# A change to a kernel

A Trainium2 kernel in raw Bass for eight cores. Each change is traced through the code before it is run; then its result is given, and at the end why.

## The inputs

From the reference program:

~~~python
kernel_name = 'mk_cond_resid_d2_seqx_r8_5944b1'
~~~

The reference program's inputs, by name, type and shape, before any split over the cores:

~~~text
x: float32 [64, 32, 512]
itok_B_6_15: int32 [64]
itok_B_2_6: int32 [64]
L0_cond_base_weight: float32 [512, 512]
L0_cond_base_bias: float32 [512]
L0_cond_lora_A_w: float32 [32, 16, 512]
L0_cond_lora_B_w: float32 [32, 512, 16]
L1_cond_W_gate: float32 [1376, 512]
L1_cond_W_up: float32 [1376, 512]
L1_cond_W_down: float32 [512, 1376]
L1_cond_A_gate: float32 [1, 16, 16, 512]
L1_cond_B_gate: float32 [1, 16, 1376, 16]
L1_cond_A_up: float32 [1, 16, 16, 512]
L1_cond_B_up: float32 [1, 16, 1376, 16]
L1_cond_A_down: float32 [1, 16, 16, 1376]
L1_cond_B_down: float32 [1, 16, 512, 16]
~~~

## The kernel

This version passes the check below.

~~~python
from contextlib import ExitStack
import concourse.bass as bass
from concourse import mybir
F32 = mybir.dt.float32
F32R = mybir.dt.float32r
U32 = mybir.dt.uint32
ALU = mybir.AluOpType
ACT = mybir.ActivationFunctionType
NCORES = 8
P = 128
SEQ = 32
H = 512
KT = H // P
R = 16
NSEQ = P // R
TOK = NSEQ * SEQ
NQ = 2
QT = TOK // NQ
QS = NSEQ // NQ
F = 1376
J = -(-F // P)
SCALE = 0.5
X_CUTS = ((0, 1), (1, 2), (2, KT))
OUT_CUTS = ((0, 2), (2, 3), (3, KT))
HALVES = (slice(0, H // 2), slice(H // 2, H))
BGU_FIRST = 4
AD_CUTS = ((0, 4), (4, 6), (6, 8), (8, J - 2), (J - 2, J))
WRING = 3
RING = 3
GURING = 3
FOLDED = J - 2
def lora_ffn_program(nc, t, outT):
    ctx = ExitStack()
    with ctx:
        def sb(name, shape, dt=F32):
            return ctx.enter_context(nc.sbuf_tensor(name, shape, dt))
        def bank(name):
            return ctx.enter_context(nc.psum_tensor(name, [P, 512], F32))
        def sem(name):
            return ctx.enter_context(nc.semaphore(name))
        def f32(part):
            return part.bitcast(F32)
        x_raw = sb("x_raw", [P, KT, TOK])
        w0_raw = sb("w0_raw", [P, KT, H])
        ffn_raw = sb("ffn_raw", [P, J, 3, H])
        mask_sb = sb("mask_sb", [P, TOK])[:]
        const_sb = sb("const_sb", [P, P + KT])
        ident_raw, bias_sb = const_sb[:, 0:P], const_sb[:, P:]
        rows_sb = sb("rows_sb", [P, 2, 2], mybir.dt.int32)
        a0_raw = sb("a0_raw", [P, H])
        a_raw = sb("a_raw", [P, 2 * H + J * P])
        agu_rows = a_raw[:, 0:2 * H].rearrange("p (s h) -> p s h", s=2)
        ad_rows = a_raw[:, 2 * H:].rearrange("p (j f) -> p j f", f=P)
        b0_raw = sb("b0_raw", [P, H])
        b_raw = sb("b_raw", [P, J * 2 * P + H])
        bgu_raw = b_raw[:, 0:J * 2 * P].rearrange("p (j s f) -> p j s f", s=2, f=P)
        bd_raw = b_raw[:, J * 2 * P:]
        zeros = sb("zeros", [P, 1])
        tick = sb("tick", [P, 6])
        ident = sb("ident", [P, P], F32R)
        x_hi, x_lo = (sb(f"x_{n}", [P, KT, TOK], F32R) for n in ("hi", "lo"))
        a0T_hi, a0T_lo = (sb(f"a0T_{n}", [P, KT, P], F32R) for n in ("hi", "lo"))
        bw_hi, bw_lo = (sb(f"bw_{n}", [P, H], F32R) for n in ("hi", "lo"))
        agu_hi, agu_lo = (sb(f"agu_{n}", [P, KT, NQ, 2, QS, R], F32R) for n in ("hi", "lo"))
        wgu_hi, wgu_lo = ([sb(f"wgu_{n}{i}", [P, 2, H], F32R) for i in range(WRING)] for n in ("hi", "lo"))
        wd_hi, wd_lo = ([sb(f"wd_{n}{i}", [P, H], F32R) for i in range(RING)] for n in ("hi", "lo"))
        bgu_hi, bgu_lo = ([sb(f"bgu_{n}{i}", [P, 2, P], F32R) for i in range(RING)] for n in ("hi", "lo"))
        ad_first = sb("ad_first", [P, 4, 2 * P], F32R)
        a0T_steps = [part[:].rearrange("p k c -> p (k c)").rearrange("p (j c) -> p j c", j=2) for part in (a0T_hi, a0T_lo)]
        ad_store = [ad_first[:], *a0T_steps, x_hi[:, 1:2], x_hi[:, 2:KT]]
        ad_parts = [store[:, i] for (first, end), store in zip(AD_CUTS, ad_store) for i in range(end - first)]
        x1_parts = sb("x1_parts", [P, KT, 2, TOK], F32R)
        t_raw = sb("t_raw", [P, TOK])
        t_hi, t_lo = (sb(f"t_{n}", [P, TOK], F32R) for n in ("hi", "lo"))
        ranklo_sb = sb("ranklo_sb", [P, NQ, QT])
        ranksum_sb = sb("ranksum_sb", [P, NQ, QT])
        tgu_raw = sb("tgu_raw", [P, 2, TOK])
        tgu_hi, tgu_lo = (sb(f"tgu_{n}", [P, 2, TOK], F32R) for n in ("hi", "lo"))
        silu_sb = [sb(f"silu_sb{i}", [P, TOK]) for i in range(RING)]
        h_raw = [sb(f"h_raw{i}", [P, TOK]) for i in range(RING)]
        h_parts = [sb(f"h_parts{i}", [P, 2, TOK], F32R) for i in range(RING)]
        tpart_raw, tpart_hi, tpart_lo = b0_raw[:, 0:TOK], x_hi[:, 0], x_lo[:, 0]
        fold_sb = b0_raw[0:64, TOK:2 * TOK].rearrange("p (q n) -> p q n", q=NQ)
        out_sb = x_raw
        out_banks = [bank(f"out_bank{m}") for m in range(KT)]
        gu_bank = [bank(f"gu_bank{i}") for i in range(GURING)]
        rank_bank = bank("rank_bank")
        a0T_bank = gu_bank[0]
        aguT_bank = gu_bank[1:3]
        adT_bank = gu_bank
        last_rank_bank = gu_bank[J % GURING]
        def ad_view(n, part):
            first, end = AD_CUTS[n]
            if first >= FOLDED:
                return ad_store[n].rearrange("p j (part c) -> p j part c", part=2)[:, :, part]
            return ad_store[n].rearrange("p j (q part c) -> p j q part c", q=NQ, part=2)[:, :, :, part]
        def adT_tile(n):
            first, end = AD_CUTS[n]
            own = adT_bank[first // 4][:, first % 4 * P:(first % 4 + end - first) * P]
            if first >= FOLDED:
                return own.rearrange("p (j c) -> p j c", c=P)
            return own.rearrange("p (j q c) -> p j q c", j=end - first, q=NQ)
        def out_tile(m):
            return out_banks[m][:, 0:TOK]
        def gu_tile(j, s):
            return gu_bank[j % GURING][:, s * TOK:(s + 1) * TOK]
        def w0_tile(k):
            return wgu_hi[1 + k // 2][:, k % 2], wgu_lo[1 + k // 2][:, k % 2]
        rows_in = sem("rows_in")
        x_in = [sem(f"x_in{i}") for i in range(len(X_CUTS))]
        w0_first_in = [sem(f"w0_first_in{half}") for half in range(2)]
        w0_in = [None] + [sem(f"w0_in{k}") for k in range(1, KT)]
        const_in, mask_in = sem("const_in"), sem("mask_in")
        gate_in, up_in, wd_in = ([sem(f"{n}_in{j}") for j in range(J)] for n in ("gate", "up", "wd"))
        a0_in, b0_in = sem("a0_in"), sem("b0_in")
        agu_in, ad_in = sem("agu_in"), sem("ad_in")
        b_in = [sem(f"b_in{c}") for c in range(2)]
        out_done = sem("out_done")
        gathered = sem("gathered")
        zeroed, row_ready, ident_ready = sem("zeroed"), sem("row_ready"), sem("ident_ready")
        x_hi_ready, x_lo_ready = sem("x_hi_ready"), sem("x_lo_ready")
        w0_hi_ready, w0_lo_ready, w0_used = sem("w0_hi_ready"), sem("w0_lo_ready"), sem("w0_used")
        a0T_done, a0T_hi_ready, a0T_lo_ready = sem("a0T_done"), sem("a0T_hi_ready"), sem("a0T_lo_ready")
        rank0_done, rankd_done = sem("rank0_done"), sem("rankd_done")
        rankd_fold_done, fold_ready, tpart_raw_ready = sem("rankd_fold_done"), sem("fold_ready"), sem("tpart_raw_ready")
        tpart_hi_ready, tpart_lo_ready = sem("tpart_hi_ready"), sem("tpart_lo_ready")
        t_raw_ready, t_hi_ready, t_lo_ready = sem("t_raw_ready"), sem("t_hi_ready"), sem("t_lo_ready")
        bw_hi_ready, bw_lo_ready = sem("bw_hi_ready"), sem("bw_lo_ready")
        l0_done, x1_hi_ready, x1_lo_ready = sem("l0_done"), sem("x1_hi_ready"), sem("x1_lo_ready")
        agu_hi_ready, agu_lo_ready = sem("agu_hi_ready"), sem("agu_lo_ready")
        rankgu_done, ranklo_ready, ranksum_ready = sem("rankgu_done"), sem("ranklo_ready"), sem("ranksum_ready")
        tgu_raw_ready, tgu_hi_ready, tgu_lo_ready = sem("tgu_raw_ready"), sem("tgu_hi_ready"), sem("tgu_lo_ready")
        wgu_hi_ready, wgu_lo_ready, wgu_used = sem("wgu_hi_ready"), sem("wgu_lo_ready"), sem("wgu_used")
        wd_hi_ready, wd_lo_ready = sem("wd_hi_ready"), sem("wd_lo_ready")
        bgu_hi_ready, bgu_lo_ready = sem("bgu_hi_ready"), sem("bgu_lo_ready")
        aguT_done, adT_done = sem("aguT_done"), sem("adT_done")
        ad_hi_ready, ad_lo_ready = sem("ad_hi_ready"), sem("ad_lo_ready")
        gu_done = sem("gu_done")
        silu_ready, h_raw_ready = sem("silu_ready"), sem("h_raw_ready")
        h_hi_ready, h_lo_ready = sem("h_hi_ready"), sem("h_lo_ready")
        down_done, fin_done = sem("down_done"), sem("fin_done")
        out_even_ready, out_odd_ready = sem("out_even_ready"), sem("out_odd_ready")
        block = ctx.enter_context(nc.Block())
        @block.sync
        def _(sp):
            def load_w0(k):
                sp.dma_start(w0_raw[:, k, :], t["w0"][k - 1]).then_inc(w0_in[k], 16)
            sp.dma_start(rows_sb[:], t["rows"]).then_inc(rows_in, 16)
            sp.dma_start(w0_raw[:, 0, HALVES[0]], t["w0_first"][0]).then_inc(w0_first_in[0], 16)
            sp.dma_start(w0_raw[:, 0, HALVES[1]], t["w0_first"][1]).then_inc(w0_first_in[1], 16)
            load_w0(1)
            sp.wait_ge(gathered, 1)
            load_w0(2)
            load_w0(3)
            sp.dma_start(mask_sb, t["mask"]).then_inc(mask_in, 16)
            pieces = [(j, s, arrived[j]) for j in range(J) for s, arrived in enumerate((gate_in, up_in, wd_in))]
            pieces.sort(key=lambda piece: piece[0] + 2 * (piece[1] == 2))
            for n, (j, s, arrived) in enumerate(pieces):
                if n in (0, 2, 4, 7):
                    sp.wait_ge(gathered, {0: 2, 2: 4, 4: 5, 7: 6}[n])
                sp.dma_start(ffn_raw[:, j, s], t["ffn"][j, s]).then_inc(arrived, 16)
            for tiles in OUT_CUTS:
                for m in range(*tiles):
                    sp.wait_ge((out_even_ready, out_odd_ready)[m % 2], m // 2 + 1)
                sp.dma_start(outT[:, slice(*tiles), :], out_sb[:, slice(*tiles), :]).then_inc(out_done, 16)
            sp.wait_ge(out_done, 16 * len(OUT_CUTS))
        @block.gpsimd
        def _(pool):
            def gather(dst, arrived, table, rows):
                nc.gpsimd.indirect_dma_start(dst, None, table, bass.IndirectOffsetOnAxis(rows.bitcast(U32), 0)
                                             ).then_inc(arrived, 16)
            def issued(n):
                nc.gpsimd.memset(tick[:, n:n + 1], 0.0).then_inc(gathered, 1)
            ids0, ids1 = rows_sb[:, 0, 0:1], rows_sb[:, 0, 1:2]
            cut = BGU_FIRST * 2 * P
            pool.wait_ge(row_ready, 1)
            gather(a0_raw[:], a0_in, t["a0"], ids0)
            issued(0)
            gather(a_raw[:, 0:2 * H], agu_in, t["a_gu"], ids1)
            issued(1)
            gather(b0_raw[:], b0_in, t["b0"], ids0)
            issued(2)
            gather(a_raw[:, 2 * H:], ad_in, t["a_d"], ids1)
            issued(3)
            gather(b_raw[:, 0:cut], b_in[0], t["b_first"], ids1)
            issued(4)
            pool.wait_ge(gate_in[1], 16)
            gather(b_raw[:, cut:], b_in[1], t["b_rest"], ids1)
            issued(5)
        @block.scalar
        def _(act):
            for i, cut in enumerate(X_CUTS):
                act.dma_start(x_raw[:, slice(*cut)], t[f"x{i}"]).then_inc(x_in[i], 16)
            act.dma_start(const_sb[:], t["const"]).then_inc(const_in, 16)
            act.wait_ge(zeroed, 1)
            nc.scalar.activation(silu_sb[0][:, 0:1], zeros[:], ACT.Silu)
            def w0_split(k):
                act.wait_ge(w0_in[k], 16)
                nc.scalar.copy(w0_tile(k)[0], w0_raw[:, k, :]).then_inc(w0_hi_ready, 1)
            def wgu_split(j, s):
                act.wait_ge((gate_in, up_in)[s][j], 16)
                if 1 <= j < WRING:
                    act.wait_ge(w0_used, 2 * (j - 1) + s + 1)
                elif j >= WRING:
                    act.wait_ge(wgu_used, 2 * (j - WRING) + s + 1)
                nc.scalar.copy(wgu_hi[j % WRING][:, s], ffn_raw[:, j, s]).then_inc(wgu_hi_ready, 1)
            def bgu_split(j):
                act.wait_ge(b_in[0 if j < BGU_FIRST else 1], 16)
                if j >= RING:
                    act.wait_ge(gu_done, j - RING + 1)
                nc.scalar.copy(bgu_hi[j % RING][:], bgu_raw[:, j]).then_inc(bgu_hi_ready, 1)
            def wd_split(j):
                act.wait_ge(wd_in[j], 16)
                if j >= RING:
                    act.wait_ge(down_done, j - RING + 1)
                nc.scalar.copy(wd_hi[j % RING][:], ffn_raw[:, j, 2]).then_inc(wd_hi_ready, 1)
            def agu_split(s):
                act.wait_ge(aguT_done, s + 1)
                nc.scalar.copy(agu_hi[:, :, :, s].rearrange("p k q c r -> p (k q) (c r)"),
                               aguT_bank[s][:].rearrange("p (k c) -> p k c", c=QS * R)).then_inc(agu_hi_ready, 1)
            def ad_split(n):
                act.wait_ge(adT_done, AD_CUTS[n][0] // 4 + 1)
                nc.scalar.copy(ad_view(n, 0), adT_tile(n)).then_inc(ad_hi_ready, 1)
            def silu(j):
                act.wait_ge(gu_done, j + 1)
                if j >= RING:
                    act.wait_ge(h_raw_ready, j - RING + 1)
                nc.scalar.activation(silu_sb[j % RING][:], gu_tile(j, 0), ACT.Silu).then_inc(silu_ready, 1)
            def h_split(j):
                act.wait_ge(h_raw_ready, j + 1)
                if j >= RING:
                    act.wait_ge(down_done, j - RING + 1)
                nc.scalar.copy(h_parts[j % RING][:, 0], h_raw[j % RING][:]).then_inc(h_hi_ready, 1)
            def t_split(n):
                act.wait_ge(t_raw_ready, n)
                nc.scalar.copy(t_hi[:], t_raw[:]).then_inc(t_hi_ready, 1)
            def x_split(i):
                own = slice(*X_CUTS[i])
                act.wait_ge(x_in[i], 16)
                nc.scalar.copy(x_hi[:, own], x_raw[:, own]).then_inc(x_hi_ready, 1)
            for half, own in enumerate(HALVES):
                act.wait_ge(w0_first_in[half], 16)
                nc.scalar.copy(w0_tile(0)[0][:, own], w0_raw[:, 0, own]).then_inc(w0_hi_ready, 1)
                x_split(half)
            w0_split(1)
            x_split(2)
            act.wait_ge(const_in, 16)
            nc.scalar.copy(ident[:], ident_raw).then_inc(ident_ready, 1)
            w0_split(2)
            act.wait_ge(a0T_done, 1)
            nc.scalar.copy(a0T_hi[:].rearrange("p k c -> p (k c)"), a0T_bank[:]).then_inc(a0T_hi_ready, 1)
            w0_split(3)
            act.wait_ge(b0_in, 16)
            nc.scalar.copy(bw_hi[:], b0_raw[:]).then_inc(bw_hi_ready, 1)
            t_split(1)
            agu_split(0)
            agu_split(1)
            wgu_split(0, 0)
            ad_split(0)
            wgu_split(0, 1)
            for m in range(KT):
                act.wait_ge(l0_done, m + 1)
                nc.scalar.activation(x1_parts[:, m, 0, :], out_tile(m), ACT.Identity,
                                     bias=bias_sb[:, m:m + 1]).then_inc(x1_hi_ready, 1)
            ad_split(1)
            ad_split(2)
            wgu_split(1, 0)
            wgu_split(1, 1)
            ad_split(3)
            ad_split(4)
            bgu_split(0)
            wgu_split(2, 0)
            act.wait_ge(rankgu_done, 1)
            parts = rank_bank[:].rearrange("p (q part n) -> p q part n", q=NQ, part=2)
            nc.scalar.copy(ranklo_sb[:], parts[:, :, 1]).then_inc(ranklo_ready, 1)
            wgu_split(2, 1)
            bgu_split(1)
            for s in range(2):
                act.wait_ge(tgu_raw_ready, s + 1)
                nc.scalar.copy(tgu_hi[:, s], tgu_raw[:, s]).then_inc(tgu_hi_ready, 1)
            bgu_split(2)
            wd_split(0)
            wgu_split(3, 0)
            wgu_split(3, 1)
            for j in range(J):
                if j == J - 1:
                    act.wait_ge(rankd_fold_done, 1)
                    nc.scalar.copy(ranklo_sb[:], parts[:, :, 1]).then_inc(ranklo_ready, 1)
                    act.wait_ge(ranksum_ready, 2)
                    nc.scalar.copy(fold_sb, ranksum_sb[64:128]).then_inc(fold_ready, 1)
                silu(j)
                if j == J - 1:
                    act.wait_ge(tpart_raw_ready, 1)
                    nc.scalar.copy(tpart_hi, tpart_raw).then_inc(tpart_hi_ready, 1)
                if 4 <= j + 3 < J:
                    wgu_split(j + 3, 0)
                h_split(j)
                if 4 <= j + 3 < J:
                    wgu_split(j + 3, 1)
                if j + 3 < J:
                    bgu_split(j + 3)
                if j + 1 < J:
                    wd_split(j + 1)
                if j == J // 2:
                    act.wait_ge(b_in[1], 16)
                    nc.scalar.copy(bw_hi[:], bd_raw).then_inc(bw_hi_ready, 1)
            t_split(2)
            for m in range(0, KT, 2):
                act.wait_ge(fin_done, m + 1)
                nc.scalar.activation(out_sb[:, m, :], out_tile(m), ACT.Identity,
                                     bias=bias_sb[:, m:m + 1]).then_inc(out_even_ready, 1)
        @block.vector
        def _(dve):
            def rest(lo, raw, hi):
                return nc.vector.tensor_tensor(lo, raw, f32(hi), ALU.subtract)
            def w0_rest(k):
                dve.wait_ge(w0_hi_ready, k + 2)
                hi, lo = w0_tile(k)
                rest(lo, w0_raw[:, k, :], hi).then_inc(w0_lo_ready, 1)
            def wgu_rest(j, s):
                dve.wait_ge(wgu_hi_ready, 2 * j + s + 1)
                rest(wgu_lo[j % WRING][:, s], ffn_raw[:, j, s], wgu_hi[j % WRING][:, s]).then_inc(wgu_lo_ready, 1)
            def bgu_rest(j):
                dve.wait_ge(bgu_hi_ready, j + 1)
                rest(bgu_lo[j % RING][:], bgu_raw[:, j], bgu_hi[j % RING][:]).then_inc(bgu_lo_ready, 1)
            def wd_rest(j):
                dve.wait_ge(wd_hi_ready, j + 1)
                rest(wd_lo[j % RING][:], ffn_raw[:, j, 2], wd_hi[j % RING][:]).then_inc(wd_lo_ready, 1)
            def agu_rest(s):
                dve.wait_ge(agu_hi_ready, s + 1)
                hi, lo = (a[:, :, :, s].rearrange("p k q c r -> p (k q) (c r)") for a in (agu_hi, agu_lo))
                rest(lo, aguT_bank[s][:].rearrange("p (k c) -> p k c", c=QS * R), hi).then_inc(agu_lo_ready, 1)
            def ad_rest(n):
                dve.wait_ge(ad_hi_ready, (1, 3, 3, 5, 5)[n])
                hi, lo = (ad_view(n, part) for part in range(2))
                rest(lo, adT_tile(n), hi).then_inc(ad_lo_ready, 1)
            def h_product(j):
                dve.wait_ge(silu_ready, j + 1)
                if j >= RING:
                    dve.wait_ge(h_lo_ready, j - RING + 1)
                nc.vector.tensor_tensor(h_raw[j % RING][:], gu_tile(j, 1), silu_sb[j % RING][:],
                                        ALU.mult).then_inc(h_raw_ready, 1)
            def h_rest(j):
                dve.wait_ge(h_hi_ready, j + 1)
                rest(h_parts[j % RING][:, 1], h_raw[j % RING][:], h_parts[j % RING][:, 0]).then_inc(h_lo_ready, 1)
            def t_rest(n):
                dve.wait_ge(t_hi_ready, n)
                rest(t_lo[:], t_raw[:], t_hi[:]).then_inc(t_lo_ready, 1)
            nc.vector.memset(zeros[:], 0.0).then_inc(zeroed, 1)
            nc.vector.memset(tgu_raw[:], 0.0).then_inc(zeroed, 1)
            dve.wait_ge(rows_in, 16)
            nc.vector.scalar_tensor_tensor(rows_sb[:, 0], rows_sb[:, 0], float(R), rows_sb[:, 1],
                                           ALU.mult, ALU.add).then_inc(row_ready, 1)
            def x_rest(i):
                own = slice(*X_CUTS[i])
                dve.wait_ge(x_hi_ready, i + 1)
                rest(x_lo[:, own], x_raw[:, own], x_hi[:, own]).then_inc(x_lo_ready, 1)
            for half, own in enumerate(HALVES):
                dve.wait_ge(w0_hi_ready, half + 1)
                hi, lo = w0_tile(0)
                rest(lo[:, own], w0_raw[:, 0, own], hi[:, own]).then_inc(w0_lo_ready, 1)
                x_rest(half)
            w0_rest(1)
            x_rest(2)
            w0_rest(2)
            dve.wait_ge(a0T_hi_ready, 1)
            rest(a0T_lo[:].rearrange("p k c -> p (k c)"), a0T_bank[:],
                 a0T_hi[:].rearrange("p k c -> p (k c)")).then_inc(a0T_lo_ready, 1)
            w0_rest(3)
            dve.wait_ge(bw_hi_ready, 1)
            rest(bw_lo[:], b0_raw[:], bw_hi[:]).then_inc(bw_lo_ready, 1)
            dve.wait_ge(rank0_done, 1)
            dve.wait_ge(mask_in, 16)
            nc.vector.tensor_tensor(t_raw[:], rank_bank[:, 0:TOK], mask_sb, ALU.mult).then_inc(t_raw_ready, 1)
            t_rest(1)
            agu_rest(0)
            agu_rest(1)
            wgu_rest(0, 0)
            ad_rest(0)
            wgu_rest(0, 1)
            for m in range(KT):
                dve.wait_ge(x1_hi_ready, m + 1)
                nc.vector.scalar_tensor_tensor(x1_parts[:, m, 1, :], out_tile(m), bias_sb[:, m:m + 1],
                                               f32(x1_parts[:, m, 0, :]), ALU.add,
                                               ALU.subtract).then_inc(x1_lo_ready, 1)
            ad_rest(1)
            ad_rest(2)
            wgu_rest(1, 0)
            wgu_rest(1, 1)
            ad_rest(3)
            ad_rest(4)
            bgu_rest(0)
            wgu_rest(2, 0)
            dve.wait_ge(ranklo_ready, 1)
            parts = rank_bank[:].rearrange("p (q part n) -> p q part n", q=NQ, part=2)
            nc.vector.tensor_tensor(ranksum_sb[:], parts[:, :, 0], ranklo_sb[:], ALU.add).then_inc(ranksum_ready, 1)
            dve.wait_ge(ranksum_ready, 1)
            dve.wait_ge(zeroed, 2)
            for s in range(2):
                for q in range(NQ):
                    rows, own, cols = slice(64 * s, 64 * s + 64), slice(64 * q, 64 * q + 64), slice(QT * q, QT * (q + 1))
                    last = nc.vector.scalar_tensor_tensor(
                        tgu_raw[own, s, cols], ranksum_sb[rows, q], SCALE, mask_sb[rows, QT * s:QT * (s + 1)],
                        ALU.mult, ALU.mult)
                last.then_inc(tgu_raw_ready, 1)
            wgu_rest(2, 1)
            for s in range(2):
                dve.wait_ge(tgu_hi_ready, s + 1)
                rest(tgu_lo[:, s], tgu_raw[:, s], tgu_hi[:, s]).then_inc(tgu_lo_ready, 1)
            bgu_rest(1)
            bgu_rest(2)
            wgu_rest(3, 0)
            for j in range(J):
                if j == J - 1:
                    dve.wait_ge(ranklo_ready, 2)
                    nc.vector.tensor_tensor(ranksum_sb[:], parts[:, :, 0], ranklo_sb[:],
                                            ALU.add).then_inc(ranksum_ready, 1)
                    dve.wait_ge(fold_ready, 1)
                    dve.wait_ge(zeroed, 3)
                    for q in range(NQ):
                        own = tpart_raw[64 * q:64 * (q + 1), q * QT:(q + 1) * QT]
                        last = nc.vector.tensor_tensor(own, ranksum_sb[0:64, q], fold_sb[:, q], ALU.add)
                    last.then_inc(tpart_raw_ready, 1)
                h_product(j)
                if j == 0:
                    wgu_rest(3, 1)
                    wd_rest(0)
                if j == J - 1:
                    dve.wait_ge(tpart_hi_ready, 1)
                    rest(tpart_lo, tpart_raw, tpart_hi).then_inc(tpart_lo_ready, 1)
                if 4 <= j + 3 < J:
                    wgu_rest(j + 3, 0)
                h_rest(j)
                if 4 <= j + 3 < J:
                    wgu_rest(j + 3, 1)
                if j + 3 < J:
                    bgu_rest(j + 3)
                if j + 1 < J:
                    wd_rest(j + 1)
                if j == J // 2:
                    dve.wait_ge(bw_hi_ready, 2)
                    rest(bw_lo[:], bd_raw, bw_hi[:]).then_inc(bw_lo_ready, 1)
                    dve.wait_ge(bw_lo_ready, 1)
                    nc.vector.memset(tpart_raw, 0.0).then_inc(zeroed, 1)
            dve.wait_ge(rankd_done, 1)
            nc.vector.scalar_tensor_tensor(t_raw[:], last_rank_bank[:, 0:TOK], SCALE, mask_sb,
                                           ALU.mult, ALU.mult).then_inc(t_raw_ready, 1)
            t_rest(2)
            for m in range(1, KT, 2):
                dve.wait_ge(fin_done, m + 1)
                nc.vector.tensor_scalar(out_sb[:, m, :], out_tile(m), bias_sb[:, m:m + 1], None,
                                        ALU.add).then_inc(out_odd_ready, 1)
        @block.tensor
        def _(pe):
            def mm(out, w, v, start=False, stop=False):
                return nc.tensor.matmul(out, w, v, start=start, stop=stop, skip_group_check=True)
            def mm3(out, w_hi, w_lo, v_hi, v_lo, start=False, stop=False):
                mm(out, w_lo, v_hi, start=start)
                mm(out, w_hi, v_lo)
                return mm(out, w_hi, v_hi, stop=stop)
            def cols(c):
                return slice(c * P, (c + 1) * P)
            def x_wait(k):
                pe.wait_ge(x_lo_ready, min(k, 2) + 1)
            def w0_rows(k, m):
                hi, lo = w0_tile(k)
                return mm3(out_tile(m), hi[:, cols(m)], lo[:, cols(m)], x_hi[:, k], x_lo[:, k])
            def b_rows(m, done):
                mm3(out_tile(m), bw_hi[:, cols(m)], bw_lo[:, cols(m)], t_hi[:], t_lo[:],
                    stop=True).then_inc(done, 1)
            def gu_weights(j, s):
                hi, lo = wgu_hi[j % WRING], wgu_lo[j % WRING]
                pe.wait_ge(wgu_hi_ready, 2 * j + s + 1)
                if s == 0 and j >= GURING:
                    pe.wait_ge(h_raw_ready, j - GURING + 1)
                for k in range(KT):
                    mm(gu_tile(j, s), hi[:, s, cols(k)], x1_parts[:, k, 1], start=(k == 0 and s == 0))
                    mm(gu_tile(j, s), hi[:, s, cols(k)], x1_parts[:, k, 0])
                pe.wait_ge(wgu_lo_ready, 2 * j + s + 1)
                for k in range(KT):
                    last = mm(gu_tile(j, s), lo[:, s, cols(k)], x1_parts[:, k, 0])
                last.then_inc(wgu_used, 1)
            def gu_ranks(j):
                pe.wait_ge(bgu_lo_ready, j + 1)
                for s in range(2):
                    last = mm3(gu_tile(j, s), bgu_hi[j % RING][:, s], bgu_lo[j % RING][:, s], tgu_hi[:, s],
                               tgu_lo[:, s], stop=True)
                last.then_inc(gu_done, 1)
            def agu_transposes(s):
                for k in range(KT):
                    last = nc.tensor.transpose(aguT_bank[s][:, cols(k)], agu_rows[:, s, cols(k)], ident_raw)
                last.then_inc(aguT_done, 1)
            def ad_transposes(first, end):
                for j in range(first, end):
                    last = nc.tensor.transpose(adT_bank[first // 4][:, cols(j - first)], ad_rows[:, j], ident_raw)
                last.then_inc(adT_done, 1)
            def ad_wait(j):
                pe.wait_ge(ad_lo_ready, 1 + sum(end <= j for _, end in AD_CUTS))
            def down_ranks(j):
                pe.wait_ge(h_lo_ready, j + 1)
                ad_wait(j)
                for q in range(NQ):
                    last = mm(rank_bank[:, q * 2 * QT:(q + 1) * 2 * QT], ad_parts[j][:, cols(q)],
                              h_parts[j % RING][:, :, q * QT:(q + 1) * QT], start=(j == 0 and q == 0),
                              stop=(j == FOLDED - 1 and q == NQ - 1))
                if j == FOLDED - 1:
                    last.then_inc(rankd_fold_done, 1)
            def down_ranks_late(j):
                out, (hi, lo) = last_rank_bank[:, 0:TOK], (ad_parts[j][:, cols(part)] for part in range(2))
                pe.wait_ge(h_hi_ready, j + 1)
                ad_wait(j)
                mm(out, lo, h_parts[j % RING][:, 0], start=(j == FOLDED))
                mm(out, hi, h_parts[j % RING][:, 0])
                pe.wait_ge(h_lo_ready, j + 1)
                return mm(out, hi, h_parts[j % RING][:, 1], stop=(j == J - 1))
            def down_ranks_folded():
                pe.wait_ge(tpart_lo_ready, 1)
                mm(last_rank_bank[:, 0:TOK], ident[:], tpart_lo)
                mm(last_rank_bank[:, 0:TOK], ident[:], tpart_hi)
            def down_rows(j, tiles=range(KT)):
                pe.wait_ge(wd_lo_ready, j + 1)
                for m in tiles:
                    last = mm3(out_tile(m), wd_hi[j % RING][:, cols(m)], wd_lo[j % RING][:, cols(m)],
                               h_parts[j % RING][:, 0], h_parts[j % RING][:, 1])
                if tiles[-1] == KT - 1:
                    last.then_inc(down_done, 1)
            def w0_tiles(k, tiles=range(KT)):
                hi, lo = w0_tile(k)
                part = tiles[-1] // 2 if k == 0 else k + 1
                pe.wait_ge(x_hi_ready, min(k, 2) + 1)
                pe.wait_ge(w0_hi_ready, part + 1)
                for m in tiles:
                    mm(out_tile(m), hi[:, cols(m)], x_hi[:, k], start=(k == 0))
                pe.wait_ge(w0_lo_ready, part + 1)
                for m in tiles:
                    mm(out_tile(m), lo[:, cols(m)], x_hi[:, k])
                x_wait(k)
                for m in tiles:
                    last = mm(out_tile(m), hi[:, cols(m)], x_lo[:, k])
                if tiles[-1] == KT - 1:
                    last.then_inc(w0_used, 1)
            w0_tiles(0, range(0, 2))
            w0_tiles(0, range(2, KT))
            w0_tiles(1)
            pe.wait_ge(const_in, 16)
            pe.wait_ge(a0_in, 16)
            for k in range(KT):
                last = nc.tensor.transpose(a0T_bank[:, cols(k)], a0_raw[:, cols(k)], ident_raw)
            last.then_inc(a0T_done, 1)
            pe.wait_ge(ident_ready, 1)
            x_wait(KT - 1)
            for m in range(KT):
                mm(out_tile(m), ident[:], x_lo[:, m])
                mm(out_tile(m), ident[:], x_hi[:, m])
            pe.wait_ge(a0T_hi_ready, 1)
            for k in range(KT):
                mm(rank_bank[:, 0:TOK], a0T_hi[:, k], x_hi[:, k], start=(k == 0))
                mm(rank_bank[:, 0:TOK], a0T_hi[:, k], x_lo[:, k])
            pe.wait_ge(a0T_lo_ready, 1)
            for k in range(KT):
                last = mm(rank_bank[:, 0:TOK], a0T_lo[:, k], x_hi[:, k], stop=(k == KT - 1))
            last.then_inc(rank0_done, 1)
            w0_tiles(2)
            pe.wait_ge(agu_in, 16)
            agu_transposes(0)
            agu_transposes(1)
            pe.wait_ge(w0_lo_ready, KT + 1)
            w0_rows(KT - 1, 0)
            w0_rows(KT - 1, 1)
            pe.wait_ge(ad_in, 16)
            ad_transposes(0, 4)
            pe.wait_ge(agu_lo_ready, 1)
            ad_transposes(4, 8)
            pe.wait_ge(bw_lo_ready, 1)
            pe.wait_ge(t_lo_ready, 1)
            b_rows(0, l0_done)
            w0_rows(KT - 1, 2)
            b_rows(1, l0_done)
            w0_rows(KT - 1, 3).then_inc(w0_used, 1)
            b_rows(2, l0_done)
            b_rows(3, l0_done)
            pe.wait_ge(agu_lo_ready, 2)
            ad_transposes(8, J)
            pe.wait_ge(ad_lo_ready, 1)
            pe.wait_ge(wgu_lo_ready, 2)
            for k in range(KT):
                pe.wait_ge(x1_lo_ready, k + 1)
                for s in range(2):
                    last = mm3(gu_tile(0, s), wgu_hi[0][:, s, cols(k)], wgu_lo[0][:, s, cols(k)], x1_parts[:, k, 0],
                               x1_parts[:, k, 1], start=(k == 0 and s == 0))
            last.then_inc(wgu_used, 2)
            pe.wait_ge(ad_lo_ready, 3)
            gu_weights(1, 0)
            for k in range(KT):
                for q in range(NQ):
                    place, toks = q * 2 * QT, slice(q * QT, (q + 1) * QT)
                    hi, lo = (a[:, k, q].rearrange("p s c r -> p (s c r)") for a in (agu_hi, agu_lo))
                    mm(rank_bank[:, place:place + 2 * QT], hi, x1_parts[:, k, :, toks], start=(k == 0 and q == 0))
                    last = mm(rank_bank[:, place:place + QT], lo, x1_parts[:, k, 0, toks],
                              stop=(k == KT - 1 and q == NQ - 1))
            last.then_inc(rankgu_done, 1)
            gu_weights(1, 1)
            pe.wait_ge(ad_lo_ready, 5)
            gu_weights(2, 0)
            gu_weights(2, 1)
            pe.wait_ge(tgu_lo_ready, 2)
            for j in range(3):
                gu_ranks(j)
            gu_weights(3, 0)
            gu_weights(3, 1)
            gu_ranks(3)
            for j in range(2):
                down_ranks(j)
                down_rows(j)
            for j in range(4, J - 1):
                gu_weights(j, 0)
                gu_weights(j, 1)
                gu_ranks(j)
                down_ranks(j - 2)
                if j == J - 2:
                    down_ranks(j - 1)
                down_rows(j - 2)
            gu_weights(J - 1, 0)
            gu_weights(J - 1, 1)
            gu_ranks(J - 1)
            down_rows(J - 3)
            down_ranks_late(J - 2)
            down_rows(J - 2, range(0, 1))
            down_ranks_folded()
            down_ranks_late(J - 1).then_inc(rankd_done, 1)
            down_rows(J - 2, range(1, KT))
            down_rows(J - 1, range(0, 2))
            pe.wait_ge(bw_lo_ready, 2)
            pe.wait_ge(t_lo_ready, 2)
            b_rows(0, fin_done)
            b_rows(1, fin_done)
            for m in range(2, KT):
                down_rows(J - 1, range(m, m + 1))
                b_rows(m, fin_done)
def kernel(**inputs):
    import numpy as np
    from concourse.bass_utils import run_bass_kernel_spmd
    def pad(w, axis):
        widths = [(0, 0)] * w.ndim
        widths[axis] = (0, J * P - F)
        return np.pad(w, widths)
    v = {k: np.asarray(a) for k, a in inputs.items()}
    x = v["x"]
    c = {n[len("L1_cond_"):]: a for n, a in v.items() if n.startswith("L1_cond_")}
    gate, up = (pad(c[n], 0).reshape(J, P, KT, P).transpose(0, 3, 2, 1).reshape(J, P, H) for n in ("W_gate", "W_up"))
    down = pad(c["W_down"], 1).reshape(H, J, P).transpose(1, 2, 0)
    b_gate, b_up = (pad(c[n][0], 1).reshape(-1, J, P, R) for n in ("B_gate", "B_up"))
    bgu = np.stack([b_gate, b_up]).transpose(1, 4, 2, 0, 3).reshape(-1, J, 2, P)
    w0 = v["L0_cond_base_weight"].reshape(H, KT, P).transpose(1, 2, 0)
    place = np.arange(P, dtype=np.int32)[:, None]
    own = np.arange(P)[:, None] // R == np.arange(TOK)[None, :] // SEQ
    shared = {
        "w0_first": np.stack([w0[0, :, own] for own in HALVES]),
        "w0": w0[1:],
        "ffn": np.stack([gate, up, down], axis=1),
        "mask": own.astype(np.float32),
        "const": np.concatenate([np.eye(P, dtype=np.float32), v["L0_cond_base_bias"].reshape(KT, P).T], axis=1),
        "a0": v["L0_cond_lora_A_w"].reshape(-1, H),
        "b0": v["L0_cond_lora_B_w"].transpose(0, 2, 1).reshape(-1, H),
        "a_gu": np.concatenate([c[n][0].reshape(-1, H) for n in ("A_gate", "A_up")], axis=1),
        "a_d": pad(c["A_down"][0], 2).reshape(-1, J * P),
        "b_first": bgu[:, :BGU_FIRST].reshape(-1, BGU_FIRST * 2 * P),
        "b_rest": np.concatenate([bgu[:, BGU_FIRST:].reshape(-1, (J - BGU_FIRST) * 2 * P),
                                  c["B_down"][0].transpose(0, 2, 1).reshape(-1, H)], axis=1),
    }
    shared = {n: np.ascontiguousarray(a) for n, a in shared.items()}
    in_maps = []
    for core in range(NCORES):
        mine = slice(core * NSEQ, (core + 1) * NSEQ)
        ids0, ids1 = v["itok_B_6_15"][mine], v["itok_B_2_6"][mine]
        own_arrays = {
            **{f"x{i}": x[mine].reshape(TOK, KT, P).transpose(2, 1, 0)[:, slice(*cut)] for i, cut in enumerate(X_CUTS)},
            "rows": np.stack([np.repeat(np.stack([ids0, ids1], axis=1), R, axis=0),
                              np.tile(place % R, (1, 2))], axis=1),
        }
        arrays = {**shared, **{n: np.ascontiguousarray(a) for n, a in own_arrays.items()}}
        in_maps.append({f"{n}_dram": a for n, a in arrays.items()})
    nc = bass.Bass("TRN2", target_bir_lowering=False)
    aps = {n[:-len("_dram")]: nc.dram_tensor(n, list(a.shape), mybir.dt.from_np(a.dtype), kind="ExternalInput").ap()
           for n, a in in_maps[0].items()}
    out = nc.dram_tensor("out_dram", [P, KT, TOK], F32, kind="ExternalOutput").ap()
    lora_ffn_program(nc, aps, out)
    got = run_bass_kernel_spmd(nc, in_maps, core_ids=list(range(NCORES))).results
    return np.concatenate([r["out_dram"].transpose(2, 1, 0).reshape(NSEQ, SEQ, H) for r in got])
~~~

## The check

Each version is built for the chip and then run in the instruction-level simulator with its race detector on. The run must end, and the outputs must be finite and agree with the reference within bounds. A version can fail by a data race, a semaphore race, a deadlock, NaN or inf, wrong values, a read of memory that it has not written, or a refusal by the build. The simulator fills memory that was never written with NaN and refuses most reads of bytes that still belong to an earlier tile.

## Change 1, to the kernel above

~~~diff
--- before.py
+++ after.py
@@ -56,7 +56,7 @@
         bgu_raw = b_raw[:, 0:J * 2 * P].rearrange("p (j s f) -> p j s f", s=2, f=P)
         bd_raw = b_raw[:, J * 2 * P:]
         zeros = sb("zeros", [P, 1])
-        tick = sb("tick", [P, 6])
+        tick = sb("tick", [P, 5])
         ident = sb("ident", [P, P], F32R)
         x_hi, x_lo = (sb(f"x_{n}", [P, KT, TOK], F32R) for n in ("hi", "lo"))
         a0T_hi, a0T_lo = (sb(f"a0T_{n}", [P, KT, P], F32R) for n in ("hi", "lo"))
@@ -87,7 +87,7 @@
         rank_bank = bank("rank_bank")
         a0T_bank = gu_bank[0]
         aguT_bank = gu_bank[1:3]
-        adT_bank = gu_bank
+        adT_bank = [gu_bank[2], gu_bank[2], rank_bank]
         last_rank_bank = gu_bank[J % GURING]
         def ad_view(n, part):
             first, end = AD_CUTS[n]
@@ -145,10 +145,14 @@
         def _(sp):
             def load_w0(k):
                 sp.dma_start(w0_raw[:, k, :], t["w0"][k - 1]).then_inc(w0_in[k], 16)
+            def load_x(i):
+                sp.dma_start(x_raw[:, slice(*X_CUTS[i])], t[f"x{i}"]).then_inc(x_in[i], 16)
             sp.dma_start(rows_sb[:], t["rows"]).then_inc(rows_in, 16)
-            sp.dma_start(w0_raw[:, 0, HALVES[0]], t["w0_first"][0]).then_inc(w0_first_in[0], 16)
+            load_x(0)
             sp.dma_start(w0_raw[:, 0, HALVES[1]], t["w0_first"][1]).then_inc(w0_first_in[1], 16)
             load_w0(1)
+            load_x(2)
+            sp.dma_start(const_sb[:], t["const"]).then_inc(const_in, 16)
             sp.wait_ge(gathered, 1)
             load_w0(2)
             load_w0(3)
@@ -156,8 +160,8 @@
             pieces = [(j, s, arrived[j]) for j in range(J) for s, arrived in enumerate((gate_in, up_in, wd_in))]
             pieces.sort(key=lambda piece: piece[0] + 2 * (piece[1] == 2))
             for n, (j, s, arrived) in enumerate(pieces):
-                if n in (0, 2, 4, 7):
-                    sp.wait_ge(gathered, {0: 2, 2: 4, 4: 5, 7: 6}[n])
+                if n in (0, 2, 4):
+                    sp.wait_ge(gathered, {0: 3, 2: 4, 4: 5}[n])
                 sp.dma_start(ffn_raw[:, j, s], t["ffn"][j, s]).then_inc(arrived, 16)
             for tiles in OUT_CUTS:
                 for m in range(*tiles):
@@ -176,24 +180,22 @@
             pool.wait_ge(row_ready, 1)
             gather(a0_raw[:], a0_in, t["a0"], ids0)
             issued(0)
+            gather(b0_raw[:], b0_in, t["b0"], ids0)
+            issued(1)
             gather(a_raw[:, 0:2 * H], agu_in, t["a_gu"], ids1)
-            issued(1)
-            gather(b0_raw[:], b0_in, t["b0"], ids0)
             issued(2)
             gather(a_raw[:, 2 * H:], ad_in, t["a_d"], ids1)
             issued(3)
             gather(b_raw[:, 0:cut], b_in[0], t["b_first"], ids1)
             issued(4)
-            pool.wait_ge(gate_in[1], 16)
+            pool.wait_ge(gate_in[0], 16)
             gather(b_raw[:, cut:], b_in[1], t["b_rest"], ids1)
-            issued(5)
         @block.scalar
         def _(act):
-            for i, cut in enumerate(X_CUTS):
-                act.dma_start(x_raw[:, slice(*cut)], t[f"x{i}"]).then_inc(x_in[i], 16)
-            act.dma_start(const_sb[:], t["const"]).then_inc(const_in, 16)
+            act.dma_start(w0_raw[:, 0, HALVES[0]], t["w0_first"][0]).then_inc(w0_first_in[0], 16)
             act.wait_ge(zeroed, 1)
             nc.scalar.activation(silu_sb[0][:, 0:1], zeros[:], ACT.Silu)
+            act.dma_start(x_raw[:, slice(*X_CUTS[1])], t["x1"]).then_inc(x_in[1], 16)
             def w0_split(k):
                 act.wait_ge(w0_in[k], 16)
                 nc.scalar.copy(w0_tile(k)[0], w0_raw[:, k, :]).then_inc(w0_hi_ready, 1)
@@ -241,8 +243,10 @@
             for half, own in enumerate(HALVES):
                 act.wait_ge(w0_first_in[half], 16)
                 nc.scalar.copy(w0_tile(0)[0][:, own], w0_raw[:, 0, own]).then_inc(w0_hi_ready, 1)
-                x_split(half)
+                if half == 0:
+                    x_split(0)
             w0_split(1)
+            x_split(1)
             x_split(2)
             act.wait_ge(const_in, 16)
             nc.scalar.copy(ident[:], ident_raw).then_inc(ident_ready, 1)
@@ -250,35 +254,35 @@
             act.wait_ge(a0T_done, 1)
             nc.scalar.copy(a0T_hi[:].rearrange("p k c -> p (k c)"), a0T_bank[:]).then_inc(a0T_hi_ready, 1)
             w0_split(3)
+            t_split(1)
             act.wait_ge(b0_in, 16)
             nc.scalar.copy(bw_hi[:], b0_raw[:]).then_inc(bw_hi_ready, 1)
-            t_split(1)
             agu_split(0)
             agu_split(1)
             wgu_split(0, 0)
-            ad_split(0)
             wgu_split(0, 1)
             for m in range(KT):
                 act.wait_ge(l0_done, m + 1)
                 nc.scalar.activation(x1_parts[:, m, 0, :], out_tile(m), ACT.Identity,
                                      bias=bias_sb[:, m:m + 1]).then_inc(x1_hi_ready, 1)
-            ad_split(1)
-            ad_split(2)
             wgu_split(1, 0)
             wgu_split(1, 1)
-            ad_split(3)
-            ad_split(4)
-            bgu_split(0)
+            ad_split(0)
             wgu_split(2, 0)
+            wgu_split(2, 1)
             act.wait_ge(rankgu_done, 1)
             parts = rank_bank[:].rearrange("p (q part n) -> p q part n", q=NQ, part=2)
             nc.scalar.copy(ranklo_sb[:], parts[:, :, 1]).then_inc(ranklo_ready, 1)
-            wgu_split(2, 1)
-            bgu_split(1)
+            ad_split(1)
+            ad_split(2)
+            bgu_split(0)
             for s in range(2):
                 act.wait_ge(tgu_raw_ready, s + 1)
                 nc.scalar.copy(tgu_hi[:, s], tgu_raw[:, s]).then_inc(tgu_hi_ready, 1)
+            bgu_split(1)
             bgu_split(2)
+            ad_split(3)
+            ad_split(4)
             wd_split(0)
             wgu_split(3, 0)
             wgu_split(3, 1)
@@ -331,7 +335,7 @@
                 hi, lo = (a[:, :, :, s].rearrange("p k q c r -> p (k q) (c r)") for a in (agu_hi, agu_lo))
                 rest(lo, aguT_bank[s][:].rearrange("p (k c) -> p k c", c=QS * R), hi).then_inc(agu_lo_ready, 1)
             def ad_rest(n):
-                dve.wait_ge(ad_hi_ready, (1, 3, 3, 5, 5)[n])
+                dve.wait_ge(ad_hi_ready, n + 1)
                 hi, lo = (ad_view(n, part) for part in range(2))
                 rest(lo, adT_tile(n), hi).then_inc(ad_lo_ready, 1)
             def h_product(j):
@@ -359,41 +363,41 @@
                 dve.wait_ge(w0_hi_ready, half + 1)
                 hi, lo = w0_tile(0)
                 rest(lo[:, own], w0_raw[:, 0, own], hi[:, own]).then_inc(w0_lo_ready, 1)
-                x_rest(half)
+                if half == 0:
+                    x_rest(0)
             w0_rest(1)
+            x_rest(1)
             x_rest(2)
             w0_rest(2)
             dve.wait_ge(a0T_hi_ready, 1)
             rest(a0T_lo[:].rearrange("p k c -> p (k c)"), a0T_bank[:],
                  a0T_hi[:].rearrange("p k c -> p (k c)")).then_inc(a0T_lo_ready, 1)
             w0_rest(3)
-            dve.wait_ge(bw_hi_ready, 1)
-            rest(bw_lo[:], b0_raw[:], bw_hi[:]).then_inc(bw_lo_ready, 1)
             dve.wait_ge(rank0_done, 1)
             dve.wait_ge(mask_in, 16)
             nc.vector.tensor_tensor(t_raw[:], rank_bank[:, 0:TOK], mask_sb, ALU.mult).then_inc(t_raw_ready, 1)
             t_rest(1)
+            dve.wait_ge(bw_hi_ready, 1)
+            rest(bw_lo[:], b0_raw[:], bw_hi[:]).then_inc(bw_lo_ready, 1)
             agu_rest(0)
             agu_rest(1)
             wgu_rest(0, 0)
-            ad_rest(0)
             wgu_rest(0, 1)
             for m in range(KT):
                 dve.wait_ge(x1_hi_ready, m + 1)
                 nc.vector.scalar_tensor_tensor(x1_parts[:, m, 1, :], out_tile(m), bias_sb[:, m:m + 1],
                                                f32(x1_parts[:, m, 0, :]), ALU.add,
                                                ALU.subtract).then_inc(x1_lo_ready, 1)
-            ad_rest(1)
-            ad_rest(2)
             wgu_rest(1, 0)
             wgu_rest(1, 1)
-            ad_rest(3)
-            ad_rest(4)
-            bgu_rest(0)
+            ad_rest(0)
             wgu_rest(2, 0)
+            wgu_rest(2, 1)
             dve.wait_ge(ranklo_ready, 1)
             parts = rank_bank[:].rearrange("p (q part n) -> p q part n", q=NQ, part=2)
             nc.vector.tensor_tensor(ranksum_sb[:], parts[:, :, 0], ranklo_sb[:], ALU.add).then_inc(ranksum_ready, 1)
+            ad_rest(1)
+            ad_rest(2)
             dve.wait_ge(ranksum_ready, 1)
             dve.wait_ge(zeroed, 2)
             for s in range(2):
@@ -403,12 +407,14 @@
                         tgu_raw[own, s, cols], ranksum_sb[rows, q], SCALE, mask_sb[rows, QT * s:QT * (s + 1)],
                         ALU.mult, ALU.mult)
                 last.then_inc(tgu_raw_ready, 1)
-            wgu_rest(2, 1)
+            bgu_rest(0)
             for s in range(2):
                 dve.wait_ge(tgu_hi_ready, s + 1)
                 rest(tgu_lo[:, s], tgu_raw[:, s], tgu_hi[:, s]).then_inc(tgu_lo_ready, 1)
             bgu_rest(1)
             bgu_rest(2)
+            ad_rest(3)
+            ad_rest(4)
             wgu_rest(3, 0)
             for j in range(J):
                 if j == J - 1:
@@ -567,10 +573,6 @@
             pe.wait_ge(w0_lo_ready, KT + 1)
             w0_rows(KT - 1, 0)
             w0_rows(KT - 1, 1)
-            pe.wait_ge(ad_in, 16)
-            ad_transposes(0, 4)
-            pe.wait_ge(agu_lo_ready, 1)
-            ad_transposes(4, 8)
             pe.wait_ge(bw_lo_ready, 1)
             pe.wait_ge(t_lo_ready, 1)
             b_rows(0, l0_done)
@@ -579,9 +581,6 @@
             w0_rows(KT - 1, 3).then_inc(w0_used, 1)
             b_rows(2, l0_done)
             b_rows(3, l0_done)
-            pe.wait_ge(agu_lo_ready, 2)
-            ad_transposes(8, J)
-            pe.wait_ge(ad_lo_ready, 1)
             pe.wait_ge(wgu_lo_ready, 2)
             for k in range(KT):
                 pe.wait_ge(x1_lo_ready, k + 1)
@@ -589,7 +588,9 @@
                     last = mm3(gu_tile(0, s), wgu_hi[0][:, s, cols(k)], wgu_lo[0][:, s, cols(k)], x1_parts[:, k, 0],
                                x1_parts[:, k, 1], start=(k == 0 and s == 0))
             last.then_inc(wgu_used, 2)
-            pe.wait_ge(ad_lo_ready, 3)
+            pe.wait_ge(agu_lo_ready, 2)
+            pe.wait_ge(ad_in, 16)
+            ad_transposes(0, 4)
             gu_weights(1, 0)
             for k in range(KT):
                 for q in range(NQ):
@@ -599,10 +600,14 @@
                     last = mm(rank_bank[:, place:place + QT], lo, x1_parts[:, k, 0, toks],
                               stop=(k == KT - 1 and q == NQ - 1))
             last.then_inc(rankgu_done, 1)
+            pe.wait_ge(ad_lo_ready, 1)
+            ad_transposes(4, 8)
             gu_weights(1, 1)
-            pe.wait_ge(ad_lo_ready, 5)
+            pe.wait_ge(ad_lo_ready, 3)
             gu_weights(2, 0)
             gu_weights(2, 1)
+            pe.wait_ge(ranksum_ready, 1)
+            ad_transposes(8, J)
             pe.wait_ge(tgu_lo_ready, 2)
             for j in range(3):
                 gu_ranks(j)
~~~

### Trace

**Step 1. Hunks in order.**
- `tick` shrinks from 6 to 5 columns.
- `adT_bank` becomes `[gu_bank[2], gu_bank[2], rank_bank]`.
- SP now issues x0, x2 and const. `load_x` increments `x_in[i]`.
- SP gates on `gathered` become 3, 4, 5 at pieces 0, 2, 4.
- Pool gathers b0 before a_gu. The last gather waits on `gate_in[0]`, and `issued(5)` goes.
- ACT issues w0_first[0] and x1.
- ACT moves `x_split(1)`, `t_split(1)`, all `ad_split`, some `bgu_split` and `wgu_split(2, 1)`.
- `ad_rest` waits `n + 1` instead of `(1, 3, 3, 5, 5)[n]`.
- DVE order follows ACT's.
- PE moves the three `ad_transposes` calls and their waits on `ad_in`, `agu_lo_ready`, `ad_lo_ready`, and adds one on `ranksum_ready`.

**Step 2. Constants.** J = 11, KT = 4, TOK = 256, QT = 128, FOLDED = 9. AD_CUTS = (0,4), (4,6), (6,8), (8,9), (9,11). Banks: four `out_banks`, three `gu_bank`, one `rank_bank`, eight in all.

**Step 3. Pool and SP.** `issued(0..4)` touches tick columns 0 to 4, which fit in 5. The largest gate is 5, reached by `issued(4)`; before it Pool waits only on `row_ready`. `gate_in[0]` is raised by piece 0, whose gate is `gathered` 3. No cycle. The last gather comes after `issued(4)`, and nothing needs `gathered` 6 now. Gather indices come from `rows_sb` after `row_ready`, as before.

**Step 4. Early loads.** Are all x and w0 pieces still loaded once? w0_first[0] and x1 come from ACT; x0, w0_first[1], w0(1), x2 and const from SP. Each has its own semaphore. ACT order is w0 half 0, x0, w0 half 1, w0(1), x1, x2. `w0_hi_ready` counts 1, 2, 3, and `x_hi_ready` counts 1, 2, 3. DVE waits match: `w0_rest(1)` needs 3, `x_rest(1)` needs 2. PE `w0_tiles(1)` needs `x_hi_ready` 2 and `w0_hi_ready` 3, both raised without PE. This place holds.

**Step 5. t and bw.** ACT `t_split(1)` waits `t_raw_ready` 1. DVE reaches that product after `w0_rest(3)`, which needs `w0_split(3)`, earlier on ACT. It also needs `rank0_done`, which PE raises once `a0T_lo_ready` is 1. Then ACT does bw_hi and DVE bw_lo. PE waits for both `bw_lo_ready` 1 and `t_lo_ready` 1 before `b_rows(0, ...)`. Closed.

**Step 6. First transposes, bank gu2.** `agu_transposes(1)` used gu_bank[2]. `ad_transposes(0, 4)` now follows `pe.wait_ge(agu_lo_ready, 2)`, so both readers of gu2 have finished. ACT `ad_split(0)` waits `adT_done` 1, and `ad_rest(0)` waits `ad_hi_ready` 1. The next ACT read of gu2 is `ad_split(1)`, which needs `adT_done` 2, raised only after PE's `ad_lo_ready` 1. The n = 0 pair is ordered. `gu_weights(1, 0)` writes gu1, whose agu readers are done.

**Step 7. Second transposes.** PE raises `rankgu_done`, waits `ad_lo_ready` 1 and runs `ad_transposes(4, 8)` into gu2, columns 0 to 511. `adT_tile(1)` is gu_bank[2] columns 0:256 and `adT_tile(2)` is columns 256:512, the same bank. Both `ad_split(1)` and `ad_split(2)` wait for 4 // 4 + 1 = 2 and 6 // 4 + 1 = 2. So ACT runs them back to back with no wait on DVE between.

What holds `ad_rest(1)`? `dve.wait_ge(ad_hi_ready, n + 1)` gives 2, met when `ad_split(1)` completes. At that moment ACT starts `ad_split(2)`, reading gu2 columns 256:512 on all 128 partitions, while DVE `ad_rest(1)` reads gu2 columns 0:256. Before the change the value was 3, so both reads by ACT preceded DVE's.

Could DVE be delayed past `ad_split(2)`? DVE's preceding instruction is the ranksum add, released by `ranklo_ready` 1. ACT raises that before `ad_split(1)`, and `ad_split(1)` itself also waits for four transposes on PE. No semaphore forces DVE to come after `ad_split(2)`: `ad_hi_ready` 3 is waited for only by `ad_rest(2)`, later. Conversely nothing makes `ad_split(2)` wait for `ad_lo_ready`. The pair is unordered, and both are released by nearly the same event.

**Step 8. Is read against read a fault?** The Trainium skill's "PSUM — Partial Sum Buffer" page states that ScalarE-read with VectorE-read on one bank and quadrant raises PSUM_COLLISION, even at disjoint columns, and that colliding readers mostly get wrong data. The two operands here cover all four quadrants. It is a bank conflict.

**Step 9. Third transposes.** `pe.wait_ge(ranksum_ready, 1)` follows both the ranklo copy and the ranksum add, so rank_bank is free for `ad_transposes(8, J)`, with `adT_done` 3. `ad_split(3)` reads rank_bank columns 0:128 and `ad_split(4)` 128:384, both waiting 3. `ad_rest(3)` now waits 4, not 5, so it can overlap `ad_split(4)` in rank_bank. The same fault occurs a second time.

**Step 10. Later users.** `gu_weights(2, 0)` follows `ad_lo_ready` 3, so gu2 has been read out. `down_ranks(0)` opens rank_bank with start. `ad_wait(0)` needs only 1, yet `h_lo_ready` 1 comes from `h_rest(0)`, queued on DVE after `ad_rest(4)`, and VectorE is strict FIFO. `ad_rest(4)` waits `ad_hi_ready` 5, so ACT's reads are done too. SBUF stores: a0T parts were last read before `rank0_done`, and x_hi chunks 1 to 3 before `adT_done` 3 on PE. No overlap there.

**Step 11. Deadlock.** PE's wait on `ad_lo_ready` 1 needs ACT through `ad_split(0)`, behind `wgu_split(1, *)` with `w0_used` 1 and 2, already raised. ACT's `wgu_split(2, *)` needs `w0_used` 3 and 4, also raised before. PE's `ad_lo_ready` 3 needs `ad_rest(2)`, reached after ranksum. `tgu_lo_ready` 2 and `bgu_lo_ready` 3 come before `ad_rest(3)` on DVE, and the splits they need come before `ad_split(3)` on ACT. `ad_split(3)` needs `adT_done` 3, which PE raises before waiting on tgu. No cycle.

**Step 12. Weighing.** The run proceeds as far as the second batch of down-A transposes. There ACT's `ad_split(2)` and DVE's `ad_rest(1)` read gu_bank[2] with nothing ordering them, and timing puts them together. The rank_bank pair follows. No earlier fault was found, and no hang or build rule stands ahead of it. The forecast is a PSUM bank conflict reported as a data race.

Verdict before the run: it fails with a data race (chance of passing: 5 in 100).

### Result

The version failed with a data race.

~~~text
PsumBankConflict: PSUM bank conflict (core 0): DVE READ(gu_bank2) and the earlier Activation READ(gu_bank2) both use PSUM bank 6, partitions 0-31, and nothing orders them: the earlier instruction is Activation instruction #31 and engine DVE is only synchronized with Activation instructions through #30.
Prior Instruction I-186 : ACT TensorCopy out=[dt.float32r@a0T_lo_set:[[512, 128], [128, 4], [1, 64]]] in=[dt.float32@gu_bank2_set+256:[[512, 128], [1, 256]]]  update:S[ad_hi_ready]++1
Current Instruction I-437 : DVE TensorTensor out=[dt.float32r@a0T_hi_set+64:[[512, 128], [128, 4], [1, 64]]] in=[dt.float32@gu_bank2_set:[[512, 128], [1, 256]], dt.float32@a0T_hi_set:[[512, 128], [128, 4], [1, 64]]] op=AluOpType.subtract  update:S[ad_lo_ready]++1
~~~

## Trying a fix

Step 7 found this fault. Current I-437 is `ad_rest(1)`, reading gu_bank2 columns 0:256; prior I-186, Activation #31, is `ad_split(2)`, reading from +256. `n + 1` synchronizes DVE only through #30, `ad_split(1)`. Step 9's rank_bank pair needs the same cure: counts 3 and 5.

~~~diff
--- before.py
+++ after.py
@@ -336,5 +336,5 @@
                 rest(lo, aguT_bank[s][:].rearrange("p (k c) -> p k c", c=QS * R), hi).then_inc(agu_lo_ready, 1)
             def ad_rest(n):
-                dve.wait_ge(ad_hi_ready, n + 1)
+                dve.wait_ge(ad_hi_ready, (1, 3, 3, 5, 5)[n])
                 hi, lo = (ad_view(n, part) for part in range(2))
                 rest(lo, adT_tile(n), hi).then_inc(ad_lo_ready, 1)
~~~

DVE now reads gu_bank[2] only after `ad_split(2)` and rank_bank only after `ad_split(4)`. The larger counts add no cycle: ACT runs each pair back to back, needing only `adT_done` 2 or 3, which PE raises from `ad_lo_ready` 1 and 3 and `ranksum_ready` 1, all supplied earlier on DVE. The reused banks and stores stay ordered by the printed waits. A fault hidden elsewhere in the reordering is the remaining risk. Chance of passing: 90 in 100.

The patched version passed the check.

The run confirms that counts 3 and 5 clear the reported conflict and that nothing else fails in the simulator; it was not run on a chip. The patch cures both pairs by real waits. It takes back the `n + 1` line and the overlaps it allowed. "DVE now reads `gu_bank[2]` only after `ad_split(2)`" is false: `agu_rest(1)` and `ad_rest(0)` read it earlier, as the first ranksum add reads rank_bank before `ad_split(4)`.

## Why change 1 failed

The rule that decides the case comes from the Trainium skill's PSUM page: ScalarE and VectorE may not be in one bank × quadrant at once, two reads included, whatever the columns. The counts 3 and 5 protected these lines before the change, for they put Vector after both Activation reads of a batch.

A chip would be harmed if the reads overlapped; that this schedule overlaps there is likely, not run.

The trace in hindsight. Step 7 decided it, with the rule from step 8. The recounts hold: `adT_done` 2 for `ad_split(1)` and `ad_split(2)`, 3 for `ad_split(3)` and `ad_split(4)`, and `rank_bank` columns 0:128 and 128:384.

The second fault, in step 9, follows from the code but was not reported, since the first stopped the run. The patched version does not have it, because `ad_rest(3)` waits for 5 there. Its passing run also settles, for the simulator, the deadlock question of step 11 and the buffer reuse of steps 6 and 10.

To carry over. When a change loosens a wait between Activation and Vector readers of PSUM, list every Activation instruction after the awaited count that uses the same bank and quadrant. Where nothing else orders it against the Vector access, disjoint columns and read-only access do not make the pair safe.
